# A change to a kernel

A Trainium2 kernel in raw Bass. Each change is traced through the code before it is run; then its result is given, and at the end why.

## The inputs

From the reference program:

~~~python
kernel_name = 'mk_xattn_ffn_d4_seqx_r8_a664a6'
~~~

The reference program's inputs, by name, type and shape:

~~~text
x: float32 [8, 128, 128]
ctx_1024: float32 [8, 128, 128]
mask_Bx1xSxS2_bk0: bool [8, 1, 128, 128]
L0_xattn_Wq: float32 [128, 128]
L0_xattn_Wk: float32 [128, 128]
L0_xattn_Wv: float32 [128, 128]
L0_xattn_Wo: float32 [128, 128]
L0_ffn_Ws: float32 [128, 8]
L0_ffn_bs: float32 [8]
L0_ffn_W1: float32 [8, 128, 512]
L0_ffn_b1: float32 [8, 512]
L0_ffn_W2: float32 [8, 512, 128]
L0_ffn_b2: float32 [8, 128]
L1_xattn_W_q: float32 [128, 128]
L1_xattn_W_k: float32 [128, 128]
L1_xattn_W_v: float32 [128, 128]
L1_xattn_W_proj: float32 [128, 128]
L1_xattn_b_proj: float32 [128]
L1_ffn_w_gate: float32 [384, 128]
L1_ffn_w_up: float32 [384, 128]
L1_ffn_w_down: float32 [128, 384]
L2_xattn_Wq: float32 [128, 128]
L2_xattn_bq: float32 [128]
L2_xattn_Wkv: float32 [128, 256]
L2_xattn_bkv: float32 [256]
L2_xattn_Wo: float32 [128, 128]
L2_xattn_bo: float32 [128]
L2_ffn_centroids: float32 [8, 128]
L2_ffn_ln_g: float32 [8, 128]
L2_ffn_ln_b: float32 [8, 128]
L2_ffn_W1: float32 [8, 128, 512]
L2_ffn_b1: float32 [8, 512]
L2_ffn_W2: float32 [8, 512, 128]
L2_ffn_b2: float32 [8, 128]
L3_xattn_Wq: float32 [16, 128, 8]
L3_xattn_bq: float32 [16, 8]
L3_xattn_Wk: float32 [16, 128, 8]
L3_xattn_bk: float32 [16, 8]
L3_xattn_Wv: float32 [16, 128, 8]
L3_xattn_bv: float32 [16, 8]
L3_xattn_Wo: float32 [128, 128]
L3_xattn_bo: float32 [128]
L3_ffn_routers: float32 [4, 128, 16]
L3_ffn_W1: float32 [16, 128, 512]
L3_ffn_W2: float32 [16, 512, 128]
~~~

## The kernel

This version passes the check below. Parts that the changes do not touch are left out, as marked.

~~~python
import concourse.bass as bass
from concourse import mybir
from contextlib import ExitStack
F32 = mybir.dt.float32
BF16 = mybir.dt.bfloat16
I32 = mybir.dt.int32
U32 = mybir.dt.uint32
U8 = mybir.dt.uint8
ALU = mybir.AluOpType
ACT = mybir.ActivationFunctionType
AX = mybir.AxisListType
P = 128
B = 8
D = 128
H, DH = 16, 8
ROWS = 16
HC = 8
HV = 4
KB = 4
# ... lines 20 to 66 left out
        self.before, self.par = before, par
# ... lines 68 to 80 left out
def build(nc, a, out):
    ctx = ExitStack()
    with ctx:
# ... lines 84 to 86 left out
        def S(name):
            if name not in sems:
                sems[name] = ctx.enter_context(nc.semaphore(name))
            return sems[name]
# ... lines 91 to 95 left out
        ctxT = sb("ctxT", [P, B * P])
        KT = sb("KT", [P, 2, B, P])
# ... lines 98 to 105 left out
        QT = scr[:, 2048:4096].rearrange("p (c b q) -> p c b q", c=2, b=B)
        Km = scr[:, 4096:6144].rearrange("p (u c v k) -> p u c v k", u=KB, c=2, v=2)
# ... lines 108 to 115 left out
        brow = scr[0:2 * 8, 4096:4096 + P].rearrange("p (h r) -> p h r", h=HC)
# ... lines 117 to 123 left out
        wk = sb("wk", [P, 4, H, ROWS])
        wv = sb("wv", [P, 4, D])
        wo = sb("wo", [P, 4, D])
        bcol = sb("bcol", [P, 8, 2])
# ... lines 128 to 134 left out
        hmask = sb("hmask", [P, HC])
        hmask4 = sb("hmask4", [P, HV])
        hmask2 = sb("hmask2", [P, 2])
        ind = sb("ind", [P, 2, 2, HC * P], BF16)
# ... lines 139 to 171 left out
        before = sb("before", [P, E16 + 1])
# ... lines 173 to 178 left out
        row = sb("row", [P, 1])
# ... lines 180 to 220 left out
        KTf = KT[:, :, :, :].rearrange("p c b k -> p (c b k)")
# ... lines 222 to 267 left out
        psum = ctx.enter_context(nc.psum_tensor("psum", [P, 8, 512], F32))
        bank = [psum[:, n, :] for n in range(8)]
# ... lines 270 to 273 left out
        def outs(i):
            return bank[3 if i == B - 1 else 7]
        VB = {2: 0, 3: 1}
        OB = {1: 0, 2: 1, 3: 2}
        WU = 4
        def pair(u):
            return psum[:, u:u + 2, :].rearrange("p a n -> p (a n)")
        PAD = [("wq", 0, 0), ("wk", 0, 1), ("wq", 2, 2), ("wk", 2, 3), ("wq", 3, 4), ("wk", 3, 5)]
        def pool_rstd(pool, link, n, i):
            t = slice(PARTS[n][i].start, PARTS[n][i].stop)
            pool.wait_ge(S("var_ready"), part(n, i))
            if n == XL[1]:
                link(pool, pool.tensor_tensor(rstd[:, t], mv[:, t, 1], eps1[:, t], ALU.add))
            else:
                link(pool, pool.tensor_scalar(rstd[:, t], mv[:, t, 1], EPS, None, ALU.add))
            pool.tensor_tensor(rstd[:, t], rstd[:, t], half[:, t], ALU.pow).then_inc(S("rstd_ready"), 1)
        def pool_two_norms(pool, link, n, i):
            t = slice(PARTS[n][i].start, PARTS[n][i].stop)
            pool.wait_ge(S("var_ready"), part(n, i))
            pool.tensor_scalar(rstd[:, t], mv[:, t, 1], EPS, None, ALU.add)
            link(pool, pool.tensor_scalar(s2[:, t], mv[:, t, 1], 1.0 + EPS, EPS * EPS, ALU.mult, ALU.add))
            pool.tensor_tensor(rstds[:, :, t], rstds[:, :, t],
                               half[:, t].unsqueeze(1).to_broadcast([P, 2, t.stop - t.start]), ALU.pow
                               ).then_inc(S("rstd_ready"), 1)
            pool.wait_ge(S("rstd_ready"), part(n, i))
            pool_shift(pool, link, s2, t)
        def pool_shift(pool, link, by, t):
            link(pool, pool.tensor_tensor(m2[:, t], mv[:, t, 0], by[:, t], ALU.mult))
            pool.tensor_scalar(m2[:, t], m2[:, t], -1.0, None, ALU.mult).then_inc(S("norm2_ready"), 1)
        def pool_attention(pool, L, tiles):
            n0 = B * L
            for i in tiles:
                if i == KB and L in OB:
                    pool.wait_ge(S("ld_bo"), 16 * 5)
                    pool.tensor_tensor(x[:, :, :], x[:, :, :], bo[:, OB[L], :].unsqueeze(1).to_broadcast([P, B, D]), ALU.add
                                       ).then_inc(S("x_biased"), 1)
                for c in range(2):
                    pool.wait_ge(S("k_copied"), 4 * L + 2 * (i // 4) + c + 1)
                    if i >= KB:
                        pool.wait_ge(S(f"weights_ps{c}"), n0 + i - KB + 1)
                    pool.tensor_tensor(Km[:, i % KB, c, :, :], KT[:, c, i, :].unsqueeze(1).to_broadcast([P, 2, P]),
                                       hmask2[:, :].unsqueeze(2).to_broadcast([P, 2, P]), ALU.mult
                                       ).then_inc(S(f"km_ready{c}"), 1)
        def act_xT(act, L, k):
            t = XT_PARTS[k]
            act.wait_ge(S("xT_ps"), 5 * CHOICE[L] + k + 2)
            act.activation(xnT[:, P * t.start:P * t.stop], bank[XT_BANK[k]][:, 0:P * len(t)], ACT.Copy
# ... lines 321 to 332 stand in the diff
                    act.wait_ge(S(f"av_ps{c}"), n0 + i - 1)
                act.activation(PT[i % 2][:, c, :], pair(WU), ACT.Exp, scale=SCALE
                               ).then_inc(S(f"exp{c}"), 1)
            def copy_oU(i):
                act.wait_ge(S("av_ps1"), n0 + i + 1)
                if i > 0:
                    act.wait_ge(S("avs_ps"), n0 + i)
                act.activation(oU[:, :], bank[6], ACT.Copy).then_inc(S("oU_copied"), 1)
# ... lines 341 to 351 stand in the diff
                if i < B:
                    exp(i, 0)
                if 0 < i <= B:
                    copy_oU(i - 1)
                if i >= B:
                    copy_oT(i - 2)
                if i >= B and L in CHOICE:
                    for k in range(2 * (i - B), 2 * (i - B) + 2):
                        act_xT(act, L, k)
                if i < B:
                    exp(i, 1)
        def tile_stats(dve, tiles, src):
            for b in tiles:
                last = dve.bn_stats(stats[:, b, :], src[:, b, :])
            return last
        def part_variance(dve, link, n, i, last):
            link(dve, last)
            for b in PARTS[n][i]:
                last = dve.bn_aggr(mv[:, b, :], stats[:, b, :])
            last.then_inc(S("var_ready"), 1)
        def normalise_tiles(dve, n, i, src, dst, tiles):
            dve.wait_ge(S("rstd_ready"), part(n, i))
            for b in tiles:
                dve.tensor_scalar(dst[:, b, :], src[:, b, :], mv[:, b, 0:1], rstd[:, b:b + 1],
                                  ALU.subtract, ALU.mult).then_inc(S("xn_ready"), 1)
        def sum_and_normalise(dve, link, n, add):
            for i, tiles in enumerate(HALVES):
                add(i)
                part_variance(dve, link, n, i, tile_stats(dve, tiles, x))
            for i, tiles in enumerate(HALVES):
                normalise_tiles(dve, n, i, x, xn, tiles)
        def dve_values(dve, L):
            if L > 0:
                dve.wait_ge(S("ld_bo"), 16 * 5)
            for n in range(2):
                dve.wait_ge(S("v_ps"), 2 * L + n + 1)
                src = bank[2 + n].rearrange("p (b h d) -> p b h d", b=4, h=H)
                dst = Va[:, 4 * n:4 * n + 4, :, 0:DH]
                if L in VB:
                    for b in range(4):
                        last = dve.tensor_tensor(dst[:, b], src[:, b],
                                                 bv[:, VB[L], :].rearrange("p (h d) -> p h d", h=H), ALU.add)
                else:
                    last = dve.tensor_copy(dst, src)
            last.then_inc(S("v_copied"), 1)
        def dve_attention(dve, link, L):
            n0 = B * L
            def shifted_queries(i):
# ... lines 400 to 402 left out
                dve.tensor_tensor(Qa[:, :, :], bank[7][:, 0:256].rearrange("p (c q) -> p c q", c=2), QT[:, :, i, :],
# ... lines 404 to 415 left out
            def maxima(i, c):
                dve.wait_ge(S(f"masked{c}" if L == 0 else f"scores{c}"), n0 + i + 1)
                dve.tensor_reduce(Mp[:, HC * c:HC * c + HC, DH:DH + 1],
                                  pair(2 * c).rearrange("p (j k) -> p j k", j=HC), AX.X, ALU.max, negate=True
# ... lines 420 to 431 left out
            def mask_exp(i, c):
                dve.wait_ge(S(f"exp{c}"), n0 + i + 1)
                e = PT[i % 2][:, c, :].rearrange("p (h q) -> p h q", h=HC)
                dve.scalar_tensor_tensor(e, e, 2.0, keepT[:, i, :].unsqueeze(1).to_broadcast([P, HC, P]), ALU.min, ALU.mult
# ... lines 436 to 466 left out
                    last = tile_stats(dve, [i - 3], x)
                if i == B:
                    part_variance(dve, link, n, 0, last)
                    if L in CHOICE:
                        centre_router()
                    normalise(B - 1)
                if i == B + 1:
                    normalise_tiles(dve, n, 0, x, xn, range(0, EARLY if L in CHOICE else 6))
                if i > 1:
                    residual(i - 2)
                if i < B and L == 1:
                    mask_exp(i, 0)
                if i + 1 < B:
                    if L == 0:
                        maxima(i + 1, 1)
                    shifted_queries(i + 1)
                if 2 < i < B:
                    dve.wait_ge(S("x_res"), n0 + i - 2)
                    last = tile_stats(dve, [i - 3], x)
                if i + 2 < B and L == 0:
                    zeros(i + 2, 0)
                if i < B and L == 1:
                    mask_exp(i, 1)
                if 0 < i < B:
                    normalise(i - 1)
                if i + 2 < B:
                    maxima(i + 2, 0)
            dve.wait_ge(S("x_res"), n0 + B)
            part_variance(dve, link, n, 1, tile_stats(dve, [B - 1], x))
            if L not in CHOICE:
                normalise_tiles(dve, n, 1, x, xn, PARTS[n][1])
        def normalise_rest(dve, L):
            n = XL[L] + 1
            if L < 3:
                normalise_tiles(dve, n, 0, x, xn, range(EARLY, 6))
            normalise_tiles(dve, n, 1, x, xn, PARTS[n][1])
        def unread(pe, b, n):
            for _ in range(n):
                pe.matmul(bank[b], identb[:, :], spareb, start=True, stop=True)
        def unread_beside(pe, n):
            for _ in range(n):
                pe.matmul(bank[6][:, 256:512], identb[:, :], spareb[:, 0:256], start=False, stop=True, skip_group_check=True)
        def pe_xnT(pe, ready, n):
            for b in range(B):
                if b == ENDED[0].stop:
                    unread(pe, 5, 5)
                pe.wait_ge(S(ready), n + b + 1)
# ... lines 514 to 519 stand in the diff
                pe.wait_ge(S("ld_wv"), 64)
                pe.wait_ge(S("fill_ready"), 2)
                pe.wait_ge(S("w_pad"), len(PAD))
                pe.wait_ge(S("late_copied"), 1)
            if L == 2:
                pe.wait_ge(S("b1_copied"), 2)
            if L == 3:
                pe.wait_ge(S("y_ready"), M0.nb + M1.nb)
                pe.wait_ge(S("hT_copied"), M0.nb + M1.nb)
            def project(w, src, n):
                h, c = n // 2, n % 2
                return pe.matmul(bank[4 + n], w[:, L, HC * c:HC * c + HC, :].rearrange("p h r -> p (h r)"),
                                 src[:, 512 * h:512 * h + 512], start=True, stop=True)
            def phase(p, n):
                i, c = p // 2, p % 2
                j, d = (p - 3) // 2, (p - 3) % 2
                scoring, weighing = i < B, 0 <= j < B
                if n == 0:
                    if scoring:
                        pe.wait_ge(S(f"km_ready{c}"), n0 + i + 1)
                        if i > 0:
                            pe.wait_ge(S(f"max{c}"), n0 + i)
                    if weighing and d == 0:
                        pe.wait_ge(S("qa_ready"), n0 + j + 1)
                        if j > 0:
                            pe.wait_ge(S("exp1"), n0 + j)
                    if weighing and d == 1:
                        pe.wait_ge(S("exp0"), n0 + j + 1)
                else:
                    pe.wait_ge(S("half_phase"), PHASES * L + p + 1)
                if scoring:
                    for s in (n, n + 2):
                        rows = slice(32 * s, 32 * s + 32)
                        ins = pe.matmul(bank[2 * c + s // 2][:, 2 * P * n:2 * P * n + 2 * P], QT[rows, c, i, :],
                                        Km[rows, i % KB, c, :, :].rearrange("p v k -> p (v k)"),
                                        start=n == 0, stop=L > 1, skip_group_check=True)
                    if n == 1 and L != 1:
                        ins.then_inc(S(f"scores{c}"), 1)
                if weighing:
                    for v in range(2):
                        for s in (1 - n, 3 - n):
                            rows = slice(32 * s, 32 * s + 32)
                            k = P * (2 * (1 - n) + v)
                            ins = pe.matmul(bank[WU + s // 2][:, k:k + P], Km[rows, j % KB, d, v, :], Qa[rows, d, :],
                                            start=n == 0 and v == 0, stop=L > 0, skip_group_check=True)
                    if n == 1 and L > 0:
                        ins.then_inc(S(f"weights_ps{d}"), 1)
# ... lines 567 to 584 left out
                for r in range(2):
                    ins = pe.matmul(bank[2 * c + r], identb[:, :], ind[:, i % 2, c, 512 * r:512 * r + 512],
                                    start=False, stop=True, skip_group_check=True)
                ins.then_inc(S(f"masked{c}"), 1)
            def turn_maxima(i):
                for c in range(2):
                    pe.wait_ge(S(f"max{c}"), n0 + i + 1)
                if i > 2:
                    pe.wait_ge(S("x_res"), n0 + i - 2)
                for c in range(2):
                    ins = pe.transpose(bank[7][:, P * c:P * c + P], Mpf[:, P * c:P * c + P], ident[:, :])
                ins.then_inc(S("max_ps"), 1)
            def attend(i, c):
                if L == 1:
                    pe.wait_ge(S("masked_exp"), 2 * i + c + 1)
                else:
                    pe.wait_ge(S(f"exp{c}"), n0 + i + 1)
                if c == 0 and i > 0:
                    pe.wait_ge(S("oU_copied"), n0 + i)
                for j in range(HC):
                    h = HC * c + j
                    p, g = 32 * (h % 4), h // 4
                    ins = pe.matmul(bank[6][p:p + DH + 1, P * g:P * g + P], Va[:, i, h, :],
                                    PT[i % 2][:, c, P * j:P * j + P], start=True, stop=True)
                ins.then_inc(S(f"av_ps{c}"), 1)
            def turn_outputs(i):
                pe.wait_ge(S("oU_copied"), n0 + i + 1)
                if i + 2 < B:
                    pe.wait_ge(S("qa_ready"), n0 + i + 3)
                elif i + 2 == B:
                    pe.wait_ge(S("x_res"), n0 + i)
                for g in range(4):
                    ins = pe.transpose(turned(i)[:, P * g:P * g + P], oU[:, P * g:P * g + P], ident[:, :])
                ins.then_inc(S("avs_ps"), 1)
            def out_transpose(i):
                pe.wait_ge(S("o_ready"), n0 + i + 1)
                pe.transpose(outs(i)[:, 0:P], o_sb[:, :], ident[:, :]).then_inc(S("oT_ps"), 1)
            def out_project(i):
                pe.wait_ge(S("oT_copied"), n0 + i + 1)
                pe.matmul(outs(i)[:, P:2 * P], oT[:, :], wo[:, L, :], start=True, stop=True
                          ).then_inc(S("proj_ps"), 1)
            def turn(n):
                for b in HALVES[n]:
                    pe.wait_ge(S("xn_ready"), XR[L] + b + 1)
                    ins = pe.transpose(bank[6 * n][:, P * (b % 4):P * (b % 4) + P], xn[:, b, :], ident[:, :])
                ins.then_inc(S("xnT_ps"), 1)
            def queries(n):
# ... lines 632 to 648 stand in the diff
            turn(0)
            queries(0)
            queries(1)
            pe.wait_ge(S("k_copied"), 4 * L + 3)
            turn(1)
            pe.wait_ge(S("q_copied"), 4 * L + 1)
            phase(0, 0)
            queries(2)
            phase(0, 1)
            pe.wait_ge(S("q_copied"), 4 * L + 2)
            pe.wait_ge(S("v_copied"), L + 1)
            phase(1, 0)
            queries(3)
            phase(1, 1)
            pe.wait_ge(S("q_copied"), 4 * L + 4)
            if L == 0:
                pe.wait_ge(S("consts"), 1)
                for c in range(2):
                    mask_zeros(0, c)
            phase(2, 0)
            turn_maxima(0)
            phase(2, 1)
            for i in range(B):
                ahead = i + 1 < B
                phase(2 * i + 3, 0)
                if ahead and L == 0:
                    mask_zeros(i + 1, 0)
                if i == B - 1 and L == 1:
                    unread(pe, 0, 4)
                if i > 1:
                    out_transpose(i - 2)
                phase(2 * i + 3, 1)
                if i > 0:
                    attend(i - 1, 1)
                if i > 1:
                    out_project(i - 2)
                if i == 0 and L > 0:
                    unread(pe, 6, 4)
                if ahead and L == 0:
                    mask_zeros(i + 1, 1)
                phase(2 * i + 4, 0)
                if ahead and L > 0:
                    turn_maxima(i + 1)
                phase(2 * i + 4, 1)
                attend(i, 0)
                if ahead and L == 0:
                    turn_maxima(i + 1)
                if i == 0 and L > 0:
                    pe.wait_ge(S("qa_ready"), n0 + 2)
                    unread(pe, 7, 2)
                if i == B - 1 and L == 1:
                    unread(pe, 0, 2)
# ... lines 701 to 730 left out
            else:
                unread(pe, 0, 2)
            turn_outputs(B - 1)
            out_project(B - 2)
            if L in CHOICE:
                turn_x(1)
                unread(pe, 6, 2)
            else:
                unread(pe, 0, 4)
# ... lines 740 to 742 left out
            else:
                unread(pe, 0, 2)
# ... lines 745 to 751 left out
            else:
                unread(pe, 0, 3)
        def steps(nb, first, last, step):
            for j in range(first, last):
# ... lines 756 to 818 left out
        def dve_blocks(dve, link, m, hots, chosen):
# ... lines 820 to 830 left out
            def hidden(j):
                e = expert(dve, m, j)
                dve.wait_ge(S("h_ps"), n0 + j + 1)
                bias = b1r[:, bass.ds(e, 1), :].rearrange("p a f -> p (a f)")
                if due(n0 + j):
                    dve.wait_ge(S("h_ready"), n0 + j)
                dve.tensor_tensor(hb[:, :], bank[1], bias, ALU.add).then_inc(S("hb_ready"), 1)
            def outputs(j, p):
                e = expert(dve, m, j)
                bias = b2r[:, e, :]
# ... lines 841 to 846 left out
                dve.tensor_tensor(ys[:, p, :], bank[3][:, 0:D], bias, ALU.add).then_inc(S("y_ready"), 1)
# ... lines 848 to 877 left out
        def dve_softmax(dve, link, k, E, bias):
# ... lines 879 to 882 left out
            link(dve, dve.tensor_tensor(v(lg), v(lg), bias.unsqueeze(1).to_broadcast([P, B, E]), ALU.add))
# ... lines 884 to 897 left out
        def pe_choice(pe):
# ... lines 899 to 911 left out
            for r in range(len(BITS)):
# ... lines 913 to 915 left out
                if r + 1 < len(BITS):
                    unread(pe, 0, 4)
# ... lines 918 to 932 left out
            for e in range(3):
                pick(e)
                if e > 0:
                    unread(pe, 3, 4 * e)
# ... lines 937 to 947 left out
        def dve_choice(dve, link):
# ... lines 949 to 1018 left out
            def add(n):
                xv = x[:, 4 * n:4 * n + 4, :].rearrange("p b d -> p (b d)")
                dve.tensor_tensor(xv, xv, bank[6 + n], ALU.add).then_inc(S("x_combined"), 1)
                dve.wait_ge(S("x_combined"), n + 1)
            sum_and_normalise(dve, link, XL[1], add)
        def pool_choice(pool, link):
# ... lines 1025 to 1034 left out
            pool.tensor_copy(same.rearrange("p (e k) -> p e k", e=HC), hmask[:, :].unsqueeze(2).to_broadcast([P, HC, ROWS])
# ... lines 1036 to 1038 left out
            pool.tensor_copy(tv[:, :, :, 1], row[:, 0:1].unsqueeze(2).to_broadcast([P, E8, B]))
# ... lines 1040 to 1062 left out
        def pe_later_weights(pe):
# ... lines 1064 to 1071 left out
            unread(pe, 5, 8)
# ... lines 1073 to 1077 left out
        def act_later_weights(act):
            act.wait_ge(S("late_ps"), 1)
            for n, dst in enumerate((wq[:, 1, :, 0:DH], wk[:, 1, :, 0:DH])):
                act.activation(dst, bank[2][:, P * n:P * n + P].rearrange("p (h d) -> p h d", h=H), ACT.Copy)
            act.activation(wv[:, 1, :], bank[2][:, 2 * P:3 * P], ACT.Copy)
# ... lines 1083 to 1090 left out
        def act_keep(act):
            act.wait_ge(S("late_ps"), 6)
            act.activation(keepT[:, :, :], psum[:, 2:4, :].rearrange("p a (b q) -> p (a b) q", b=4), ACT.Copy, scale=-1.0 / FILL, bias=1.0).then_inc(S("late_copied"), 1)
        def scale_of(k):
            return qs[:, k, :] if k < 3 else qo[:, k - 3, :]
        def dve_scale(dve, link, k, unit=None):
            if unit is not None:
                link(dve, dve.tensor_scalar(am[:, 4:5], unit, 1.0 / QMAX, None, ALU.mult))
            dst = scale_of(k)
# ... lines 1100 to 1102 left out
            link(dve, dve.tensor_scalar(dst[:, 0:1], am[:, 5:6], by, TINY, ALU.mult, ALU.max))
            ins = dve.reciprocal(dst[:, 1:2], dst[:, 0:1])
            if unit is not None:
                link(dve, ins)
                ins = dve.tensor_scalar(dst[:, 1:2], dst[:, 1:2], unit, None, ALU.mult)
            ins.then_inc(S("q_scale"), 1)
            dve.wait_ge(S("q_scale"), k + 1)
            return dst
# ... lines 1111 to 1114 left out
        def dve_quantised(dve, link):
# ... lines 1116 to 1127 left out
            def row_max_products(which):
                for n in range(6):
                    dve.wait_ge(S("gu_ps"), 6 * which + n + 1)
                    c, k, h = GU[n] if which == 0 else GU[n // 2 + 3 * (n % 2)]
# ... lines 1132 to 1162 left out
                dve.wait_ge(S("up_taken"), c + 1)
                link(dve, dve.tensor_tensor(QV[:, c, :], QVi[:, c, :], QUi[:, c, :], ALU.mult))
                last = largest(c)
            link(dve, last)
            largest_of_all()
            link(dve, dve.tensor_tensor(rs[:, 9:10], qv[:, 0:1], qu[:, 0:1], ALU.mult))
            qw = dve_scale(dve, link, 4, rs[:, 9:10])
            for v in (QV[:, 0, 0:512], QV[:, 0, 512:1024], QV[:, 1, :]):
                link(dve, dve.tensor_scalar(v, v, qw[:, 1:2], MAGIC, ALU.mult, ALU.add))
                dve.tensor_scalar(v, v, MAGIC, None, ALU.subtract).then_inc(S("o_whole"), 1)
            def add(n):
                dve.wait_ge(S("down_ps"), n + 1)
                xv = x[:, 4 * n:4 * n + 4, :].rearrange("p b d -> p (b d)")
                dve.scalar_tensor_tensor(xv, bank[n], qw[:, 0:1], xv, ALU.mult, ALU.add).then_inc(S("x_quantised"), 1)
                dve.wait_ge(S("x_quantised"), n + 1)
            sum_and_normalise(dve, link, XL[2], add)
        def act_quantised(act):
            act.activation(spare[:, :], half[:, 0:1], ACT.Sigmoid)
            act.wait_ge(S("xnT_ps"), 6)
            act.wait_ge(S("q_scale"), 1)
            act.activation(xnT[:, 512:1024], bank[1], ACT.Identity, scale=scale_of(0)[:, 1:2], bias=magic
                           ).then_inc(S("act_scaled"), 1)
            act.wait_ge(S("gu_ps"), 6)
            act.wait_ge(S("q_scale"), 2)
            qg = scale_of(1)
            for c in range(1, QC):
                act.activation(QGi[:, c, :].rearrange("p (h n) -> p h n", h=2), psum[:, PAIRS[c], :], ACT.Copy,
                               scale=qg[:, 1:2]).then_inc(S("gate2_taken"), 1)
            for c in range(QC):
                if c == 0:
                    act.wait_ge(S("gate_taken"), 1)
                else:
                    act.wait_ge(S("gate2_taken"), c)
                act.activation(QV[:, c, :], QGi[:, c, :], ACT.Sigmoid, scale=qg[:, 0:1]).then_inc(S("act_step"), 1)
                act.wait_ge(S("act_step"), c + 1)
                act.activation(QVi[:, c, :], QV[:, c, :], ACT.Copy, scale=65536.0).then_inc(S("sigmoid_whole"), 1)
            act.wait_ge(S("q_scale"), 3)
            for c in range(QC):
                act.activation(QUi[:, c, :].rearrange("p (h n) -> p h n", h=2), psum[:, PAIRS[c], :], ACT.Copy,
                               scale=scale_of(2)[:, 1:2]).then_inc(S("up_taken"), 1)
            act.wait_ge(S("q_scale"), 4)
            for c in range(1, QC):
                act.activation(QVi[:, c, :], QV[:, c, :], ACT.Copy, scale=scale_of(3)[:, 1:2]).then_inc(S("act_scaled"), 1)
            b1p = bank[6][:, 0:FC * E8].rearrange("p (c e) -> p c e", c=FC)
            act.wait_ge(S("b1_folded_ps"), 1)
            act.activation(b1rows, bank[6][0:E8, :], ACT.Copy).then_inc(S("b1_copied"), 1)
            act.wait_ge(S("b1_folded_ps"), 2)
# ... lines 1210 to 1215 stand in the diff
            act.wait_ge(S("act_step"), QC + 1)
            act.activation(QV[:, 2, :], QV[:, 2, :], ACT.Identity, bias=unmagic).then_inc(S("act_scaled"), 1)
        def pool_quantised(pool):
            pool.memset(hT[:, :], 0.0).then_inc(S("b1z_clear"), 1)
            pool.memset(hs[:, :], 0.0).then_inc(S("b1z_clear"), 1)
            pool.wait_ge(S("b1z_clear"), 2)
            pool.tensor_copy(lnz[:, :, E8 - 1], lnT[:, 1, :]).then_inc(S("b1z_clear"), 1)
            pool.tensor_copy(lanesx[:, :, :], lanes[:, :].unsqueeze(2).to_broadcast([P, P, NG]))
        def pe_quantised(pe):
            def fold_b1_rows(experts):
                y = bank[6][0:E8, :]
                for e in experts:
                    if e == 0:
                        pe.matmul(y, ident[0:E8, 0:E8], b8[:, :], start=True, stop=False)
                        pe.wait_ge(S("b1z_clear"), 3)
                    ins = pe.matmul(y, lnz[:, e, E8 - 1 - e:2 * E8 - 1 - e], W1[2][:, F * e:F * e + F],
                                    start=False, stop=e == E8 - 1)
                    if e == E8 - 1:
                        ins.then_inc(S("b1_folded_ps"), 1)
            def turn_b1():
                pe.wait_ge(S("b1_copied"), 1)
                for c in range(FC):
                    ins = pe.matmul(bank[6][:, E8 * c:E8 * c + E8], b1rows[:, P * c:P * c + P], ident[0:E8, 0:E8],
                                    start=True, stop=True)
                ins.then_inc(S("b1_folded_ps"), 1)
            def product(which, n):
                c, k, h = GU[n]
                pe.matmul(bank[k], wqT[:, which, P * c:P * c + P], xnT[:, 512 * h:512 * h + 512], start=True, stop=True
                          ).then_inc(S("gu_ps"), 1)
            pe.wait_ge(S("ld_e2"), 16 * (1 + FC))
            pe.wait_ge(S("ld_b2"), 32)
            pe.wait_ge(S("oU_copied"), 2 * B)
            pe_xnT(pe, "xn_ready", 3 * B)
            pe_scale(pe, 0)
            unread_beside(pe, 12)
            pe.wait_ge(S("late_copied"), 5)
            for n in range(6):
                if n % 3 == 0:
                    pe.wait_ge(S("xnT_copied"), 5 + n // 3)
                product(0, n)
            pe_scale(pe, 1)
            unread_beside(pe, 14)
            for c in range(QC):
                if c == 0:
                    pe.wait_ge(S("gate_taken"), 1)
                else:
                    pe.wait_ge(S("gate2_taken"), c)
                product(1, c)
                product(1, c + 3)
            pe_scale(pe, 2)
            fold_b1_rows(range(E8 - 2))
            pe_scale(pe, 3)
# ... lines 1268 to 1276 stand in the diff
                elif c == 1:
                    pe.wait_ge(S("o_whole"), 3)
                else:
                    pe.wait_ge(S("act_scaled"), 4)
                for b in HALVES[n]:
                    ins = pe.matmul(bank[n][:, P * (b % 4):P * (b % 4) + P], QV[:, c, P * b:P * b + P],
                                    wqT[:, 2, P * c:P * c + P], start=c == 0 and b % 4 == 0, stop=c == QC - 1,
                                    skip_group_check=True)
                if c == QC - 1:
                    ins.then_inc(S("down_ps"), 1)
        LAY = [M1] + MC
        group_experts = {}
        def order(li):
            return ORDER if li >= 0 else ORDER8
        def chain_group(li, g):
            return LAY[li + 1].before + g
        def static(li, g):
            return order(li)[g] < GS
        def at(li, d):
            return order(li).index(GS + d)
        def staged(li, d):
            return 2 * GD * (li + 1) + d + 1
        def rows_in(li, g):
            n = g // XG + 1
            if li >= 0:
                n += (NG - g % XG + XG - 1) // XG * li + (NG8 - g % XG + XG - 1) // XG
            return 16 * n
        def staged_experts(engine, li, d):
            if d % 2 == 0:
                _, group_experts[engine] = nc.values_load_multi_w_load_instructions(
                    be[0:1, 2 * d:2 * d + NS], engines=[engine], min_val=0, max_val=LAY[li + 1].E - 1,
                    skip_runtime_bounds_check_because="a count of at most E experts, clamped to E - 1 when written")
            return group_experts[engine][2 * (d % 2):2 * (d % 2) + 2]
        def weights(w, ring, li, g, u):
            q = order(li)[g]
            if q < GS:
                return w[LAY[li + 1].layer][:, F * (NS * q + u):F * (NS * q + u) + F]
            return ring[(2 * (q - GS) + u // 2) % len(ring)][:, F * (u % 2):F * (u % 2) + F]
        def logits_due(li, part):
            return 3 if li == 0 else 2 * li + 2 + part
        def lanes_due(li, b):
            return 1 if li < 0 else 2 * li + 2 + b // (OLD[li] // 2)
        def sp_combined(sp):
            sp.wait_ge(S("rows_out"), 16 * NG8)
            for h in range(2):
                sp.dma_start(yt[:, 4 * h:4 * h + 4, :],
                             yb_d[512 * h:512 * h + 512, :].rearrange("(b p) d -> p b d", p=P)
# ... lines 1324 to 1350 left out
        def act_routed(act):
            def normalise_again(i):
                act.wait_ge(S("norm2_ready"), i + 1)
                for b in PARTS[XL[2] + 1][i]:
                    act.activation(xn2[:, b, :], x[:, b, :], ACT.Identity, scale=s2[:, b:b + 1], bias=m2[:, b:b + 1]
# ... lines 1356 to 1375 left out
        def act_layer(act, li):
            k = LAY[li + 1]
            nt = OLD[li]
            if li == 0:
                act.wait_ge(S("norm2_ready"), len(ENDED) + 1)
                for b in range(EARLY, 6):
                    act.activation(xn[:, b, :], x[:, b, :], ACT.Identity, scale=rstd[:, b:b + 1], bias=m2[:, b:b + 1]
# ... lines 1383 to 1526 left out
        def dve_routed(dve, link):
# ... lines 1528 to 1540 left out
            dve.tensor_scalar(tok2[:, :, 1], lane[:, 0:B], -1.0, row[:, 0:1], ALU.mult, ALU.add)
# ... lines 1542 to 1624 left out
        def dve_layer(dve, link, li):
# ... lines 1626 to 1665 left out
            dve.tensor_scalar(fromg[:, 0:nt, 1, :], groupn[:, 0:nt, :], row[:, 0:1], None, ALU.mult
# ... lines 1667 to 1673 left out
            with nc.allow_low_precision(reason="the sum of two whole numbers, written as a row's number"):
# ... lines 1675 to 1750 left out
        def pe_routed(pe):
            k = M1
            unread(pe, 2, 4)
# ... lines 1754 to 1775 left out
            unread(pe, 2, 3)
# ... lines 1777 to 1803 left out
        def pe_layer(pe, li):
# ... lines 1805 to 1819 left out
            if li == 0:
                unread(pe, 6, 4)
            else:
                unread(pe, 6, 6)
# ... lines 1824 to 1832 left out
            unread(pe, 6, 18)
# ... lines 1834 to 1842 left out
            unread(pe, 6, 14)
# ... lines 1844 to 1886 left out
        def _(sp):
            row = lambda ap: ap.rearrange("(a n) -> a n", a=1)
# ... lines 1889 to 1896 left out
            sp.dma_start(wv[:, 0, :], a["L0_xattn_Wv"]).then_inc(S("ld_wv0"), 16)
# ... lines 1898 to 1906 left out
            sp.dma_start(bs8[:, :], row(a[k + "bs"]).to_broadcast([P, E8])).then_inc(S("ld_b0"), 16)
# ... lines 1908 to 1915 left out
            sp.dma_start(wv[:, 2, :], a["L2_xattn_Wkv"][:, D:2 * D]).then_inc(S("ld_wv"), 16)
            sp.dma_start(wv[:, 3, :].rearrange("p (h k) -> p h k", h=H), hdk(a["L3_xattn_Wv"])).then_inc(S("ld_wv"), 16)
            sp.dma_start(wo[:, 2, :], a["L2_xattn_Wo"]).then_inc(S("ld_wv"), 16)
            sp.dma_start(wo[:, 3, :], a["L3_xattn_Wo"]).then_inc(S("ld_wv"), 16)
            sp.dma_start(bv[:, 0, :], row(a["L2_xattn_bkv"][D:2 * D]).to_broadcast([P, D])).then_inc(S("ld_bo"), 16)
            sp.dma_start(bv[:, 1, :], a["L3_xattn_bv"].rearrange("h (a d) -> a (h d)", a=1).to_broadcast([P, D])
                         ).then_inc(S("ld_bo"), 16)
            for n, k in enumerate(["L1_xattn_b_proj", "L2_xattn_bo", "L3_xattn_bo"]):
                sp.dma_start(bo[:, n, :], row(a[k]).to_broadcast([P, D])).then_inc(S("ld_bo"), 16)
# ... lines 1925 to 1940 left out
            with nc.allow_non_contiguous_dma(reason="the numbers beside each row"):
# ... lines 1942 to 1973 left out
        def _(pool):
            link = Link(S("pool_step"))
            def pad(entries):
                for name, layer, n in entries:
                    dst = (wq if name == "wq" else wk)[:, layer, :, 0:DH]
                    pool.tensor_copy(dst, wraw[:, n, :].rearrange("p (h d) -> p h d", h=H)).then_inc(S("w_pad"), 1)
# ... lines 1980 to 1985 left out
            pool.memset(brow[0:8, :, DH:DH + 1], 0.0).then_inc(S("brow_clear"), 1)
            pool.memset(wq[:, :, :, :], 0.0)
            pool.memset(half[:, :], -0.5)
            link(pool, pool.memset(wk[:, :, :, :], 0.0))
            pool.wait_ge(S("ld_w0"), 32)
            pad(PAD[0:2])
            pool.memset(tri[:, :], 1.0)
            pool.memset(hmask[:, :], 1.0)
            pool.memset(Va[:, :, :, DH:DH + 1], 1.0)
            link(pool, pool.memset(Mp[:, :, :], 0.0))
            pool_rstd(pool, link, XL[0], 0)
            link(pool, pool.affine_select(out=hmask[:, :], in_=hmask[:, :], compare_op=ALU.is_ge, fill=0.0, base=0,
                                          pattern=[[-ROWS, HC]], channel_multiplier=1))
            link(pool, pool.affine_select(out=hmask[:, :], in_=hmask[:, :], compare_op=ALU.is_ge, fill=0.0,
                                          base=ROWS - 1, pattern=[[ROWS, HC]], channel_multiplier=-1))
            link(pool, pool.tensor_tensor(hmask4[:, :], hmask[:, 0:HV], hmask[:, HV:HC], ALU.add))
            pool.tensor_tensor(hmask2[:, :], hmask4[:, 0:2], hmask4[:, 2:4], ALU.add)
            pool.wait_ge(S("ident_ready"), 1)
            pool.tensor_copy(identb[:, :], ident[:, :]).then_inc(S("consts"), 1)
            pool.memset(ones[:, :], 1.0)
            pool.memset(onesb[:, :], 1.0)
            pool.memset(hT[:, :], 0.0).then_inc(S("consts"), 1)
            pool.iota(iot[:, :], [[1, P]], 0, 0)
            pool.iota(iotp[:, :], [[0, 1]], 0, 1)
            link(pool, pool.affine_select(out=tri[:, :], in_=tri[:, :], compare_op=ALU.is_gt, fill=0.0, base=0,
                                          pattern=[[1, P]], channel_multiplier=-1))
            pool.tensor_scalar(erev[:, :], iot[:, 0:E16], -1.0, float(E16), ALU.mult, ALU.add)
            pool.tensor_copy(lanes[:, :], iot[:, :])
            pool.tensor_scalar(groups[:, :], iot[:, 0:NG], OWN / P - GS, None, ALU.add)
            pool.tensor_scalar(far[:, :], iot[:, 0:E16], -float(SB), float(SB * (E16 - 1)), ALU.mult, ALU.add)
            pool.tensor_copy(row[:, :], iotp[:, :])
            pool_attention(pool, 0, range(KB))
            pool.tensor_scalar(blank[:, 0, :], iot[:, 0:NG], float(P), float(B * P), ALU.mult, ALU.add)
            pool.tensor_copy(blank[:, 1, :], iotp[:, 0:1].to_broadcast([P, NG]))
            pool.tensor_scalar(jrow[:, :], iot[0:1, 0:NB], float(SB), None, ALU.mult)
            pool.memset(blocks[:, 0:1], 0.0)
            pool.tensor_scalar(own[:, :], identb[:, :], OWN, None, ALU.mult)
            pool.memset(ohb[:, :], 0.0)
            pool.memset(padrow[:, 0:2 * D], 0.0)
            pool.memset(padrow[:, 2 * D:RW], float(PAD_ID))
            for n, spare_rows in enumerate((B * P, NG * P)):
                pool.tensor_scalar(offs[:, n, :], iot[:, 0:NG], float(P), -float(spare_rows), ALU.mult, ALU.add)
                pool.memset(zrow[:, n, 0:NG], float(spare_rows))
                pool.memset(zrow[:, n, NG:2 * NG], 0.0)
            link(pool, pool.tensor_scalar(tiles[:, :], iot[:, 0:B], float(P), None, ALU.mult))
            link(pool, pool.tensor_scalar(ids[:, :, :], tiles[:, :].unsqueeze(2).to_broadcast([P, B, RW - 2 * D]), row[:, 0:1], None,
                                          ALU.add))
# ... lines 2033 to 2039 stand in the diff
                    for i in range(2):
                        pool_rstd(pool, link, XL[L], i)
                    pool.wait_ge(S("xn_ready"), XR[L] + B)
                pool_attention(pool, L, range(first, B))
                if L == 0:
                    pool.wait_ge(S("ld_mask"), 16)
                    pool.tensor_scalar(fill[:, :, :], mask8[:, :, :], 1.0, -FILL, ALU.subtract, ALU.mult
                                       ).then_inc(S("fill_ready"), 1)
                for i in range(2):
                    (pool_two_norms if L == 2 else pool_rstd)(pool, link, XL[L] + 1, i)
                    if L == 3 and i == 0:
                        pool.wait_ge(S("rstd_ready"), part(XL[L] + 1, i))
                        pool_shift(pool, link, rstd, slice(EARLY, 6))
                if L == 0:
                    pool.wait_ge(S("ld_w"), 16 * (len(PAD) - 2))
                    pad(PAD[2:])
                    pool_choice(pool, link)
                if L == 1:
                    pool_quantised(pool)
                if L == 2:
                    pool.wait_ge(S("spare_cleared"), 16 * 5)
                    pool_routed(pool)
                if L == 3:
                    for li in range(NT):
                        pool_layer(pool, link, li)
        @block.scalar
        def _(act):
            act.dma_start(x[:, :, :], a["x"].rearrange("b p d -> p b d")).then_inc(S("ld_x"), 16)
            for n, k in enumerate(["L0_xattn_Wq", "L0_xattn_Wk"]):
                act.dma_start(wraw[:, n, :], a[k]).then_inc(S("ld_w0"), 16)
            for n in range(2):
                act.wait_ge(S("ctx_ps"), n + 1)
                act.activation(ctxT[:, 512 * n:512 * n + 512], bank[n], ACT.Copy).then_inc(S("ctx_copied"), 1)
            act.wait_ge(S("ctx_ps"), 3)
            act.activation(bcol[:, :, :].rearrange("p n c -> p (n c)"), bank[2][:, 0:16], ACT.Copy
                           ).then_inc(S("ctx_copied"), 1)
            for L in range(4):
                act_attention(act, L)
                if L == 0:
                    act_softmax(act, M0, E8)
                    act_later_weights(act)
                    act_keep(act)
                    act_blocks(act, M0)
                if L == 1:
                    act_quantised(act)
                if L == 2:
                    act_routed(act)
# ... lines 2087 to 2161 left out
~~~

## The check

Each version is built for the chip and then run in the instruction-level simulator with its race detector on. The run must end, and the outputs must be finite and agree with the reference within bounds. A version can fail by a data race, a semaphore race, a deadlock, NaN or inf, wrong values, a read of memory that it has not written, or a refusal by the build. The simulator fills memory that was never written with NaN and refuses most reads of bytes that still belong to an earlier tile. The race detector takes semaphore waits and drains, with what follows from them, as order. Queue order serves between TensorE's matmuls and transposes, except in the row-tile case below; on another engine it does not order a compute instruction's write after an earlier compute instruction's read, whatever the distance. It also counts as data races, when nothing orders them, two engines on one PSUM bank and 32-partition quadrant, reads included; two matmuls from different row tiles of one tiling mode into one bank and quadrant; and two Pool instructions in which different Q7 cores both read or both write the same 16 partitions, the cores being counted from each operand's start partition. A wait on an engine's compute instruction covers its earlier compute instructions. Most reads of SBUF or PSUM bytes last written under another tensor's name are refused, padding included.

## Change 1, to the kernel above

~~~diff
--- before.py
+++ after.py
@@ -321,12 +321,12 @@
                            ).then_inc(S("xT_copied"), 1)
         def act_attention(act, L):
             n0 = B * L
-            def copies(dst, src_sem, done, row, which):
+            def copy_queries(which):
                 for n in which:
                     h, c = n // 2, n % 2
-                    act.wait_ge(S(src_sem), 4 * L + n + 1)
-                    act.activation(dst[:, c, 4 * h:4 * h + 4, :].rearrange("p b k -> p (b k)"), bank[4 + n],
-                                   ACT.Identity, bias=bcol[:, row, c:c + 1]).then_inc(S(done), 1)
+                    act.wait_ge(S("q_ps"), 4 * L + n + 1)
+                    act.activation(QT[:, c, 4 * h:4 * h + 4, :].rearrange("p b k -> p (b k)"), bank[4 + n],
+                                   ACT.Identity, bias=bcol[:, L, c:c + 1]).then_inc(S("q_copied"), 1)
             def exp(i, c):
                 act.wait_ge(S(f"weights_ps{c}"), n0 + i + 1)
                 if i > 1:
@@ -341,11 +341,12 @@
             def copy_oT(i):
                 act.wait_ge(S("oT_ps"), n0 + i + 1)
                 act.activation(oT[:, :], outs(i)[:, 0:P], ACT.Copy).then_inc(S("oT_copied"), 1)
-            copies(KT, "k_ps", "k_copied", 4 + L, range(4))
+            if L != 2:
+                act_keys(act, L, 4)
             for n in range(2):
                 act.wait_ge(S("xnT_ps"), 2 * XT[L] + n + 1)
                 act.activation(xnT[:, 512 * n:512 * n + 512], bank[6 * n], ACT.Copy).then_inc(S("xnT_copied"), 1)
-                copies(QT, "q_ps", "q_copied", L, range(2 * n, 2 * n + 2))
+                copy_queries(range(2 * n, 2 * n + 2))
             for i in range(B + 2):
                 if 1 < i < B:
                     copy_oT(i - 2)
@@ -514,6 +515,23 @@
                 ins = pe.transpose(bank[b // 4][:, P * (b % 4):P * (b % 4) + P], xn[:, b, :], ident[:, :])
                 if b % 4 == 3:
                     ins.then_inc(S("xnT_ps"), 1)
+        def pe_values(pe, L):
+            for b in range(B):
+                ins = pe.matmul(bank[2 + b // 4][:, P * (b % 4):P * (b % 4) + P], ctxT[:, P * b:P * b + P],
+                                wv[:, L, :], start=True, stop=True)
+                if b % 4 == 3:
+                    ins.then_inc(S("v_ps"), 1)
+        def pe_keys_ahead(pe, L):
+            for n in range(4):
+                h, c = n // 2, n % 2
+                pe.matmul(bank[2 + n], wk[:, L, HC * c:HC * c + HC, :].rearrange("p h r -> p (h r)"),
+                          ctxT[:, 512 * h:512 * h + 512], start=True, stop=True).then_inc(S("k_ps"), 1)
+        def act_keys(act, L, first):
+            for n in range(4):
+                h, c = n // 2, n % 2
+                act.wait_ge(S("k_ps"), 4 * L + n + 1)
+                act.activation(KT[:, c, 4 * h:4 * h + 4, :].rearrange("p b k -> p (b k)"), bank[first + n],
+                               ACT.Identity, bias=bcol[:, 4 + L, c:c + 1]).then_inc(S("k_copied"), 1)
         def pe_attention(pe, L):
             n0 = B * L
             if L == 1:
@@ -632,17 +650,16 @@
                 pe.wait_ge(S("xnT_copied"), 2 * XT[L] + n // 2 + 1)
                 pe.wait_ge(S("k_copied"), 4 * L + n + 1)
                 project(wq, xnT, n).then_inc(S("q_ps"), 1)
-            for n in range(2):
-                project(wk, ctxT, n).then_inc(S("k_ps"), 1)
-            for b in range(B):
-                ins = pe.matmul(bank[2 + b // 4][:, P * (b % 4):P * (b % 4) + P], ctxT[:, P * b:P * b + P],
-                                wv[:, L, :], start=True, stop=True)
-                if b % 4 == 3:
-                    ins.then_inc(S("v_ps"), 1)
-            if L == 1:
-                pe.wait_ge(S("x_combined"), 2)
-            for n in range(2, 4):
-                project(wk, ctxT, n).then_inc(S("k_ps"), 1)
+            if L == 2:
+                unread(pe, 5, 12)
+            else:
+                for n in range(2):
+                    project(wk, ctxT, n).then_inc(S("k_ps"), 1)
+                pe_values(pe, L)
+                if L == 1:
+                    pe.wait_ge(S("x_combined"), 2)
+                for n in range(2, 4):
+                    project(wk, ctxT, n).then_inc(S("k_ps"), 1)
             if L == 3:
                 pe.wait_ge(S("x_plus"), 1)
                 unread(pe, 0, 14)
@@ -1210,6 +1227,7 @@
             act.activation(nb1[:, 0:FC, :], b1p, ACT.Copy, scale=-1.0)
             act.wait_ge(S("b1z_clear"), 1)
             act.activation(b1z[:, :, :, E8 - 1], b1p, ACT.Copy).then_inc(S("b1_copied"), 1)
+            act_keys(act, 2, 2)
             act.wait_ge(S("q_scale"), 5)
             act.activation(QV[:, 2, :], QV[:, 2, :], ACT.Identity, scale=scale_of(4)[:, 1:2], bias=magic
                            ).then_inc(S("act_step"), 1)
@@ -1268,9 +1286,11 @@
             pe.wait_ge(S("up_taken"), QC)
             fold_b1_rows(range(E8 - 2, E8))
             turn_b1()
-            unread(pe, 5, 15)
+            pe_keys_ahead(pe, 2)
+            unread(pe, 0, 2)
             pe_scale(pe, 4)
-            unread(pe, 5, 7)
+            pe.wait_ge(S("k_copied"), 4 * 2 + 2)
+            pe_values(pe, 2)
             for c, n in ((0, 0), (0, 1), (1, 0), (2, 0), (1, 1), (2, 1)):
                 if c == 0:
                     pe.wait_ge(S("o_whole"), n + 1)
@@ -2033,7 +2053,9 @@
             pool.tensor_scalar(tiles[:, :], iot[:, 0:B], float(P), OWN - P * (B + GS), ALU.mult, ALU.add
                                ).then_inc(S("consts"), 1)
             for L in range(4):
-                first = [KB, 0, 0, 1][L]
+                first = [KB, 0, 2, 1][L]
+                if L == 2:
+                    pool.wait_ge(S("o_whole"), 3)
                 if L > 0:
                     pool_attention(pool, L, range(first))
                 if L > 0:
~~~

### Trace

1. The hunks in order.
- `copies` becomes `copy_queries`: banks 4+n to `QT`, waits `q_ps`, increments `q_copied`, bias column L.
- `act_attention`: `act_keys(act, L, 4)` is called except for L=2.
- New `pe_values` (banks 2, 3, `v_ps`), `pe_keys_ahead` (banks 2 to 5, `k_ps`) and `act_keys` (bank `first+n` to `KT`, `k_copied`).
- `pe_attention`: L=2 issues `unread(pe, 5, 12)` in place of its key and value projections.
- `act_quantised`: `act_keys(act, 2, 2)` before the wait `q_scale` 5.
- `pe_quantised`: keys ahead, `unread(pe, 0, 2)`, `pe_scale(4)`, wait `k_copied` 10, `pe_values`.
- Pool: `first` for L=2 goes from 0 to 2, with a new wait `o_whole` 3. It writes `Km` slots 0 and 1.

2. `copy_queries` and `act_keys` for L other than 2. Query n=3 gives h=1, c=1, bank 7, `QT[:, 1, 4:8, :]` and bias `bcol[:, L, 1:2]`, as before. Keys with first=4 use banks 4 to 7 and bias row 4+L, the old arguments. In `pe_attention` the order for L=0, 1, 3 is still two keys, values, the `x_combined` wait at L=1, two keys. These layers are unaltered.

3. Semaphore counts for L=2. `k_ps` stands at 8 after L=1. `pe_keys_ahead` makes 9 to 12, and `act_keys` waits 4*2+n+1 = 9, 10, 11, 12. `k_copied` goes 8 to 12. `v_ps` goes 4 to 6, and `dve_values` waits 5 and 6. L=3 then projects for 13 to 16 and values 7, 8. No step is counted twice, because L=2 takes the `unread` branch and skips `act_keys` in attention.

4. Could PE overwrite banks 2 to 5 while products are being read? Before the last `fold_b1_rows`, PE waits `up_taken`, QC. ACT's `up_taken` copies read `psum[:, PAIRS[c], :]` for every c, and they follow `q_scale` 3, which follows the DVE maxima of those products. The gate products in the same banks were released by `gate_taken` and `gate2_taken`. So both ACT and DVE are finished with the product banks. The same wait covers `unread(pe, 0, 2)`.

5. Does `pe_scale(4)` touch the key banks? Its body is left out. `pe_scale(1)` and `pe_scale(2)` run while six product results are still needed, and `pe_scale(3)` runs inside the open accumulation `y = bank[6][0:E8, :]`. A bank other than the six product banks and bank 6 is the consistent reading; the exact bank is not visible.

6. Values over keys. `pe_values` writes banks 2 and 3, which hold keys n=0, 1. The wait `k_copied` 4*2+2 = 10 covers ACT's reads of bank 2 (count 9) and bank 3 (count 10). Banks 4 and 5 may still be read by ACT; PE next writes banks 2, 3, then 0, 1 for the down products. Every value matmul has start=True with disjoint columns and no later accumulation, so the cleared has_written bits described in the Trainium skill's PSUM page harm nothing.

7. Next writer of bank 5: `unread(pe, 5, 12)` at L=2. Is ACT's read of key n=3 ordered before it? The down loop at c=2 waits `act_scaled` 4. Increments are xnT (1), QVi c=1, 2 (2, 3), and the final `QV[:, 2, :]` (4), which sits after `act_keys(act, 2, 2)` on ACT. A wait on a compute instruction covers the engine's earlier compute instructions, so all four key reads are finished. `queries(0)` and `queries(1)` on banks 4 and 5 come later on PE, behind the same `act_scaled` 4.

8. Values live long in banks 2 and 3. Between `pe_values` and the DVE copies, PE writes bank 0 and 1 (down), 5 (unread), 0 and 6 (turn), 4 to 6 (queries), and `phase(0, ·)` with c=0, banks 0 and 1. `phase(1, 0)` writes banks 2 and 3 only after `v_copied` L+1 = 3. Nothing printed overwrites the values early.

9. Bank 6: `turn_b1` results are read by ACT before `act_keys`; PE waits `b1_copied` 2 at L=2 before `turn(1)`. The old L=2 key writes to banks 6 and 7 are gone, which removes accesses only.

10. Inputs of the early projections. `wk[:, 2]` is covered by `w_pad` 6 and `wv[:, 2]` by `ld_wv` 64; both are waited by PE in `pe_attention` at L=1, earlier in its stream. `ctxT` and `bcol` were filled at the start, and L=3 still projects from `ctxT`, so it survives.

11. `KT` is now written during the quantised stage. Earlier readers are Pool's `Km` products of L=1, i up to 7; ACT's exp waits `weights_ps` for i=7, which depends on `km_ready` 16. They are finished. Is `KT` aliased through `KTf` by quantised data? Those view lines are left out. `QV`, `QVi` and `QUi` carry three chunks of 1024 columns, 3072 words, while `KT` has 2*8*128 = 2048, so none of these 4-byte views fits within it. `wqT` is awaited at `late_copied` 5, and ACT's later weights are called right after L=0, before L=1 used `KT`, so placement there is implausible. An unseen smaller alias stays a residual risk.

12. `Km` early: i=0, 1 write `scr` words 4096 to 5119, with `k_copied` waits 9 and 10, and key n=c for h=0 is exactly those. Slots 0 and 1 were last read by L=1 tiles 4 and 5, long finished. Is scratch of the quantised stage still alive there? At `o_whole` 3 the DVE has finished its `QVi * QUi` products and the scaling of QV chunks 0 and 1, so QGi, QVi and QUi are dead. QV itself is still read by PE, and chunk 2 is still processed by ACT; its address is left out. The limit of two slots, with 5120 to 6143 untouched, fits a layout in which QV starts above, but the printed lines do not prove it.

13. `km_ready` counts: range(2) then range(2, 8) gives eight per c, in order. For i ≥ 4 the `weights_ps` waits are unchanged, and `i == KB` with L=2 still occurs once.

14. Cycles? PE issues the keys without needing ACT again after `b1_copied` 1. ACT copies the keys, then waits `q_scale` 5, which DVE makes from products whose ACT inputs (`act_scaled`, `up_taken`) precede `act_keys`. Pool waits `o_whole` 3 after finishing `pool_quantised`; DVE needs no Pool work of layer 2 to reach it. PE's wait for 10 needs only ACT's first two copies. No cycle forms.

15. Weighing: counts, banks and inputs close. The riskiest access is Pool's early write of `Km` slots 0 and 1 over scratch, closed as far as printed by `pool.wait_ge(S("o_whole"), 3)`; the early `KT` write comes second. Neither shows a fault, so the forecast is a pass, with some doubt for hidden aliases.

Verdict before the run: it passes the check (chance of passing: 77 in 100).

### Result

The version passed the check. It also gave the right result on a Trainium2 chip.

## Why change 1 passed

A near version failed with a data race:

~~~text
PsumBankConflict: PSUM bank conflict (core 0): Activation READ(psum) and the earlier PE WRITE(psum) both use PSUM bank 6, partitions 0-31, and nothing orders them: the earlier instruction is PE instruction #1446 and engine Activation is only synchronized with PE instructions through #1440.
Prior Instruction I-9508 :  PE Matmult out=[dt.float32@psum_set+3072:[[4096, 128], [1, 512]]] in=[dt.bfloat16@fill_set:[[1024, 128], [1, 512]], dt.bfloat16@identb_set:[[128, 128], [1, 128]]] start_tensor_calc=True stop_tensor_calc=True tile_size=(128, 128) tile_position=(0, 0) 
[cut]
~~~

From that version to this one:

~~~diff
--- before.py
+++ after.py
@@ -1288,5 +1288,5 @@
             turn_b1()
             pe_keys_ahead(pe, 2)
-            unread(pe, 6, 2)
+            unread(pe, 0, 2)
             pe_scale(pe, 4)
             pe.wait_ge(S("k_copied"), 4 * 2 + 2)
~~~

The easiest place to break is the filler matmul pair issued straight after `turn_b1()` and `pe_keys_ahead(pe, 2)`. At that moment ACT may still be reading bank 6 through `b1p`: it has only `act.wait_ge(S("b1_folded_ps"), 2)`, which the last matmul of `turn_b1` meets.

The near version wrote `unread(pe, 6, 2)` there. Its message names a PE Matmult over 512 columns at `psum_set+3072`, which is 6*512, so bank 6. ACT was synchronised only through PE #1440, while the write was #1446. Likely #1440 is the last `turn_b1` matmul, followed by four key matmuls and the two fillers.

This version writes `unread(pe, 0, 2)`. Bank 0 has no pending reader: before the last fold PE passed `pe.wait_ge(S("up_taken"), QC)`, behind which lie the ACT copies of the products and, through `q_scale` 3, likely the DVE maxima. The next printed writer of bank 0 is the down product, on PE itself.

The deciding rule is that two engines on one bank and quadrant need an order. The check states it, the message applies it, and the Trainium skill's PSUM page states it for the chip.

The key banks hold because `pe.wait_ge(S("k_copied"), 4 * 2 + 2)` precedes `pe_values`, and `act_scaled` 4 follows all four key copies.

The trace in hindsight. Step 4 decided the filler's place: it tied `unread(pe, 0, 2)` to the `up_taken` wait. Steps 6 and 7 closed the key banks; the recount gives 10 and 4, as written. Step 9 mentions ACT's bank 6 reads but does not test the filler against them.

Step 4 rests partly on the unseen `GU` and `PAIRS`, step 5 guesses the bank of `pe_scale`, step 11 the placement of `KT` views, and step 12 the address of `QV`. The pass shows that no conflict the checker detects arose from these placements, and the chip gave the right result; it does not reveal the addresses.

To carry over. When filler matmuls move or early projections are inserted, list for the filler's whole bank every engine whose read may still be pending, and find the wait on PE that covers it. The semaphore that released the reader does not protect it from a later PE write.
